# A change to a kernel

A Trainium2 kernel in raw Bass for eight cores. Each change is traced through the code before it is run; then its result is given, and at the end why.

## The inputs

From the reference program:

~~~python
kernel_name = 'mk_conv_seq_d2_conv_nchw192_9d1003'
~~~

The reference program's inputs, by name, type and shape, before any split over the cores:

~~~text
x: float32 [4, 192, 128, 128]
L0_conv_g1: float32 [192]
L0_conv_b1: float32 [192]
L0_conv_w_qkv: float32 [576, 192, 1, 1]
L0_conv_w_dw: float32 [576, 1, 3, 3]
L0_conv_temp: float32 [6, 1, 1]
L0_conv_w_head: float32 [6, 6, 3, 3]
L0_conv_w_proj: float32 [192, 192, 1, 1]
L0_conv_g2: float32 [192]
L0_conv_b2: float32 [192]
L0_conv_w_fc1: float32 [384, 192]
L0_conv_b_fc1: float32 [384]
L0_conv_w_fc2: float32 [192, 384]
L0_conv_b_fc2: float32 [192]
L0_conv_w_sa: float32 [1, 192, 3, 3]
L0_conv_b_sa: float32 [1]
L1_conv_ln_w: float32 [192]
L1_conv_ln_b: float32 [192]
L1_conv_in_proj_w: float32 [384, 192]
L1_conv_conv_w: float32 [192, 1, 3, 3]
L1_conv_conv_b: float32 [192]
L1_conv_x_proj_w: float32 [4, 20, 192]
L1_conv_dt_proj_w: float32 [4, 192, 12]
L1_conv_dt_proj_b: float32 [4, 192]
L1_conv_A_log: float32 [4, 192, 4]
L1_conv_Ds: float32 [4, 192]
L1_conv_out_norm_w: float32 [192]
L1_conv_out_norm_b: float32 [192]
L1_conv_out_proj_w: float32 [192, 192]
~~~

## The kernel

This version passes the check below. Parts that the changes do not touch are left out, as marked.

~~~python
import concourse.bass as bass
from concourse import mybir
from contextlib import ExitStack
import numpy as np
FP32 = mybir.dt.float32
BF16 = mybir.dt.bfloat16
FP32R = mybir.dt.float32r
ALU = mybir.AluOpType
ACT = mybir.ActivationFunctionType
AXX = mybir.AxisListType.X
B, C, HH, WW = 1, 192, 128, 128
CORES, IMAGES = 8, 4
L = HH * WW
P = 96
ROWS = 4
NPX = ROWS * WW
CHUNKS = HH // ROWS
# ... lines 18 to 23 left out
class Chunk:
    def __init__(self, b, j, i):
# ... lines 26 to 36 left out
        self.is_convolved = self.is_real or self.is_last
    def back(self, k):
        return Chunk(self.b, self.j, self.i - k)
# ... lines 40 to 52 left out
def attention_statistics(nc, d):
    with ExitStack() as ctx:
        def sb(name, shape, dt=FP32):
            return ctx.enter_context(nc.sbuf_tensor("a_" + name, shape, dt))
# ... lines 57 to 61 left out
        def sem(name):
            sems.append(nc.alloc_semaphore("a_" + name))
            return sems[-1]
# ... lines 65 to 67 left out
        ident = sb("ident", [P, P])
        ln_gb = sb("ln_gb", [P, 2, 2])
# ... lines 70 to 85 left out
        raw = [sb(f"raw{p}", [P, 4, ROWS + 2, WW + 2]) for p in range(2)]
        v_raw = [sb(f"v_raw{p}", [P, 2, NPX]) for p in range(2)]
        zeros = sb("zeros", [P, WW])
        prod = [sb(f"prod{i}", [P, ROWS, WW]) for i in range(PRODS)]
        qc = [sb(f"qc{p}", [P, 2, ROWS, WW]) for p in range(2)]
        kc = [sb(f"kc{p}", [P, 2, ROWS, WW]) for p in range(2)]
        k_squares = sb("k_squares", [P, ROWS, WW])
        k_sums = sb("k_sums", [P, 2, CHUNKS + 1])
        k_sum = sb("k_sum", [P, 2])
        qkt = sb("qkt", [128, ROWS, 2, 2, P])
# ... lines 96 to 111 left out
        acc_ps = [ps(f"acc_ps{h}", [P, ROWS, WW]) for h in range(3)]
# ... lines 113 to 143 left out
        raw_ready = sem("raw_ready")
        conv_seq = sem("conv_seq")
# ... lines 146 to 156 left out
        VTAPS, PTAPS, PSUMS, TURNS = 27, 9, 8, 4
        loads = [(ident, d["ident"][0:P, 0:P]), (wdw, d["wdw"]), (ln_gb, d["ln1_gb"]), (wqkv, d["wqkv"])]
# ... lines 159 to 165 left out
        def _(sp):
# ... lines 167 to 173 left out
            def store_v(k):
                sp.wait_ge(qkv_evac, k.q * 6 + 6)
                px = bass.ds((k.s * ROWS + 1) * WW, NPX)
# ... lines 177 to 201 left out
            for dst, src in loads:
# ... lines 203 to 217 left out
        def _(pool):
# ... lines 219 to 225 left out
            for p in range(2):
                nc.gpsimd.memset(raw[p][:, :, :, 0:1], 0.0)
                last = nc.gpsimd.memset(raw[p][:, :, :, WW + 1:WW + 2], 0.0)
# ... lines 229 to 240 left out
            def start(b):
                pool.wait_ge(zero_row_ready, 1)
                pool.wait_ge(img_done, b)
                clear(raw[0][:, :, 0:2, 1:WW + 1])
# ... lines 245 to 254 left out
            def step(k):
                if isinstance(k.j, int) and k.s == CHUNKS + 2:
                    pool.wait_ge(conv_seq, k.back(3).c * VTAPS)
                    pool.wait_ge(prod_ready, k.back(3).c * PTAPS)
                    clear(raw[0][:, :, 2:3, 1:WW + 1])
# ... lines 260 to 263 left out
                if k.back(3).is_convolved:
# ... lines 265 to 268 left out
        def _(dve):
            dve.wait_ge(bias_ready, 1)
            nc.vector.tensor_copy(qkv_bias[:], acc_ps[0][:, 0, 0:6]).then_inc(bias_taken, 1)
            def conv(k, lo, hi):
                if lo == 0:
                    dve.wait_ge(raw_ready, k.c + 1)
# ... lines 275 to 278 left out
                for t in range(lo, hi):
                    dy, dx = TAPS[t]
                    for n, (src, out) in enumerate(tiles):
                        window = raw[k.p][:, src, dy:dy + ROWS, dx:dx + WW]
                        w = wdw[:, src, t:t + 1]
                        if k.c or t:
                            dve.wait_ge(conv_seq, k.c * VTAPS + 3 * (t - 1) + n + 1)
                        if t == 0:
                            ins = nc.vector.tensor_scalar(acc_ps[n][:], window, w, None, ALU.mult)
                        else:
                            ins = nc.vector.scalar_tensor_tensor(out if t == 8 else acc_ps[n][:], window, w,
                                                                 acc_ps[n][:], ALU.mult, ALU.add)
                        ins.then_inc(conv_seq, 1)
# ... lines 292 to 296 left out
            def normalize(k):
# ... lines 298 to 302 left out
                for h in range(2):
                    last = nc.vector.scalar_tensor_tensor(x1[k.p][:, h], xc[k.p][:, h], ln_gb[:, h, 0:1], stat_ps[:],
                                                          ALU.mult, ALU.mult)
                last.then_inc(x1_ready, 1)
            def step(k):
# ... lines 308 to 310 left out
                if older.is_convolved:
# ... lines 312 to 314 left out
                if older.is_convolved:
                    conv(older, 6, 9)
            def prepare_head():
                dve.wait_ge(end_loaded, DMA * len(end_loads))
                for dx in range(3):
                    nc.vector.tensor_tensor(head_w[:, :, 3 * dx:3 * dx + 3, :], head_w[:, :, 3 * dx:3 * dx + 3, :],
                                            head_mask[:], ALU.mult).then_inc(v_prep, 1)
# ... lines 322 to 329 left out
            def end(b):
# ... lines 331 to 340 left out
                eye = ident[:].unsqueeze(1).broadcast_to([P, 2, P])
                after(link(nc.vector.reduce_sum(k_sum[:], k_sums[:], axis=AXX)))
                for h in range(2):
                    last = nc.vector.tensor_scalar(dk[:, h], ident[0:P, :], k_sum[:, h:h + 1], None, ALU.mult)
                link(last)
                dq_done = link(nc.vector.tensor_tensor(dq[:], gram_ps[:, :, 0:P], eye, ALU.mult))
# ... lines 347 to 364 left out
                for h in range(2):
                    last = nc.vector.tensor_scalar(gs[:, h], gs[:, h], nqs[:, h:h + 1], temp[:, h:h + 1],
                                                   ALU.mult, ALU.mult)
                k = link(last)
                after(k)
                k = link(nc.vector.tensor_tensor(s_pad[:, :, 1:HD + 1], gs[:], nks[:], ALU.mult))
# ... lines 371 to 373 left out
                link(nc.vector.tensor_scalar(mx[:], mx[:], -1.0, None, ALU.mult))
# ... lines 375 to 377 left out
                for h in range(2):
                    for j in range(3):
                        r = slice(32 * j, 32 * j + 32)
                        last = nc.vector.tensor_scalar(attn_bd[r, h, r], ex[r, h], sm[r, h:h + 1], None, ALU.mult)
# ... lines 382 to 388 left out
        def _(act):
            act.wait_ge(w_ready, 1)
            act.wait_ge(w_loaded, DMA * len(loads))
# ... lines 392 to 401 left out
            def rows_above(k):
# ... lines 403 to 405 left out
                act.wait_ge(conv_seq, k.back(1).c * VTAPS)
                act.wait_ge(prod_ready, k.back(1).c * PTAPS)
                act.wait_ge(raw_ready, k.c)
                nc.scalar.copy(raw[k.p][:, :, 0:2, 1:WW + 1],
                               raw[1 - k.p][:, :, ROWS:ROWS + 2, 1:WW + 1]).then_inc(carried, 1)
                if k.is_last:
                    act.wait_ge(zeros_ready, k.b * 2 + 2)
                    act.wait_ge(carried, (k.b + 1) * CHUNKS)
                    act.sem_inc(raw_ready, 1)
            def take_qkv(k, t):
                act.wait_ge(qkv_ready, k.q * 6 + t + 1)
                if t < 4:
                    nc.scalar.activation(raw[k.p][:, t, 2:ROWS + 2, 1:WW + 1],
# ... lines 419 to 424 left out
                if t == 3:
                    act.wait_ge(qkv_evac, k.q * 6 + 4)
                    act.wait_ge(carried, k.c)
                    act.sem_inc(raw_ready, 1)
# ... lines 429 to 433 left out
            def product(k, t):
                if t == 0:
                    act.wait_ge(raw_ready, k.c + 1)
# ... lines 437 to 440 left out
                nc.scalar.activation(prod[(k.c * PTAPS + t) % PRODS][:], raw[k.p][:, 1, dy:dy + ROWS, dx:dx + WW], ACT.Identity,
                                     scale=wdw[:, 1, t:t + 1], bias=consts[:, 1:2]).then_inc(prod_ready, 1)
            def square_k(k):
                act.wait_ge(conv_seq, (k.c + 1) * VTAPS)
                rows = slice(1 if k.is_first else 0, 1 if k.is_last else ROWS)
# ... lines 446 to 453 left out
            def step(k):
                newer, older, oldest = k.back(2), k.back(3), k.back(4)
                def products(lo, hi):
                    for n in range(lo, hi):
                        if older.is_convolved:
# ... lines 459 to 462 left out
                def turned_rows(i, of_k):
                    if oldest.is_convolved:
# ... lines 465 to 468 left out
                if newer.is_convolved:
# ... lines 470 to 488 left out
                if oldest.is_convolved:
# ... lines 490 to 504 left out
        def _(pe):
            pe.wait_ge(w_ready, 1)
            pe.wait_ge(w_loaded, DMA * len(loads))
            for t in range(6):
                for h in range(2):
                    last = nc.tensor.matmul(acc_ps[0][:, 0, t:t + 1], wqkv[:, h, t * P:(t + 1) * P], ln_gb[:, h, 1:2],
                                            start=(h == 0), stop=(h == 1))
            last.then_inc(bias_ready, 1)
            def turn(k, i, of_k):
                if of_k or i:
                    pe.wait_ge(conv_seq, (k.c + 1) * VTAPS)
                else:
                    pe.wait_ge(add_seq, (k.c + 1) * PSUMS)
                    pe.wait_ge(conv_seq, (k.c + 1) * VTAPS)
                pe.wait_ge(turn_evac, k.c * TURNS + 2 * i + of_k)
                source = kc if of_k else qc
                for r in range(2):
                    for h in range(2):
                        last = nc.tensor.transpose(turn_ps[:, r, h], source[k.p][:, h, 2 * i + r], ident[:])
                last.then_inc(turned, 1)
            def gram(k):
                pe.wait_ge(turn_evac, (k.c + 1) * TURNS)
                rows = range(1 if k.is_first else 0, 1 if k.is_last else ROWS)
# ... lines 528 to 548 left out
            def step(k):
# ... lines 550 to 554 left out
                def turn_rows(i, of_k):
                    if oldest.is_convolved:
# ... lines 557 to 567 left out
                if oldest.is_convolved:
# ... lines 569 to 589 left out
def attention_and_mlp(nc, d):
    with ExitStack() as ctx:
        def sb(name, shape, dt=FP32):
            return ctx.enter_context(nc.sbuf_tensor("b_" + name, shape, dt))
# ... lines 594 to 598 left out
        def sem(name):
            sems.append(nc.alloc_semaphore("b_" + name))
            return sems[-1]
        VTAPS, IN_DMAS = 18, 3
        mean_w = sb("mean_w", [P, P])
        ln_gb = sb("ln_gb", [P, 2, 2])
# ... lines 605 to 617 left out
        raw = [sb(f"raw{p}", [P, 2, ROWS + 2, WW + 2]) for p in range(2)]
        v = [sb(f"v{p}", [P, 2, ROWS, WW]) for p in range(2)]
# ... lines 620 to 635 left out
        acc_ps = [ps(f"acc_ps{h}", [P, ROWS, WW]) for h in range(2)]
# ... lines 637 to 648 left out
        conv_seq = sem("conv_seq")
# ... lines 650 to 673 left out
        loads = [(ln_gb, d["ln2_gb"]), (ln1_gb, d["ln1_gb"]), (w1, d["w1"]), (b1, d["b1"]), (w2, d["w2"]), (b2, d["b2"]), (wsa, d["wsa"]), (wdw, d["wdw"])]
# ... lines 675 to 685 left out
            def back(self, k):
                return Turn(self.j, self.i - k, self.b)
# ... lines 688 to 702 left out
        def _(sp):
            def load(b, s, p, waits=True):
# ... lines 705 to 708 left out
                rows = bass.ds(s * NPX, (ROWS + 2) * WW)
                for h in range(2):
                    sp.dma_start(raw[p][:, h, :, 1:WW + 1],
# ... lines 712 to 718 left out
            def store_taps(b, s, p):
                sp.wait_ge(taps_copied, b * CHUNKS + s + 1)
                sp.dma_start(planes[b, :, bass.ds(s * ROWS + 1, ROWS), 1:WW + 1],
# ... lines 722 to 750 left out
            for dst, src in loads:
# ... lines 752 to 766 left out
        def _(pool):
# ... lines 768 to 770 left out
            for p in range(2):
                nc.gpsimd.memset(raw[p][:, :, :, 0:1], 0.0)
                nc.gpsimd.memset(raw[p][:, :, :, WW + 1:WW + 2], 0.0)
# ... lines 774 to 808 left out
        def _(dve):
            dve.wait_ge(w_loaded, DMA * len(loads))
# ... lines 811 to 813 left out
            for h in range(2):
                last = nc.vector.tensor_scalar(w1[:, h], w1[:, h], ln_gb[:, h, 0:1], None, ALU.mult)
# ... lines 816 to 838 left out
            def normalize(k):
# ... lines 840 to 844 left out
                nc.vector.tensor_tensor(xg[k.p][:], xn[k.p][:], r, ALU.mult).then_inc(xg_done, 1)
            def conv(k, lo, hi):
                if not k.is_real:
                    return
                for t in range(lo, hi):
                    dy, dx = TAPS[t]
                    for h in range(2):
                        window = raw[k.p][:, h, dy:dy + ROWS, dx:dx + WW]
                        w = wdw[:, 4 + h, t:t + 1]
                        if k.q or t:
                            dve.wait_ge(conv_seq, k.q * VTAPS + 2 * (t - 1) + h + 1)
                        if t == 0:
                            dve.wait_ge(xv_loaded[k.p], (k.pairs + 1) * IN_DMAS * DMA)
                            ins = nc.vector.tensor_scalar(acc_ps[h][:], window, w, None, ALU.mult)
                        else:
                            if t == 8 and k.q >= 2:
                                dve.wait_ge(o_ready, k.q - 1)
                            ins = nc.vector.scalar_tensor_tensor(v[k.p][:, h] if t == 8 else acc_ps[h][:], window, w,
                                                                 acc_ps[h][:], ALU.mult, ALU.add)
                        ins.then_inc(conv_seq, 1)
# ... lines 865 to 884 left out
        def _(act):
            act.wait_ge(w_ready, 1)
            act.wait_ge(w_loaded, DMA * len(loads))
# ... lines 888 to 937 left out
        def _(pe):
            pe.wait_ge(w_ready, 1)
            pe.wait_ge(w_loaded, DMA * len(loads))
            for t in range(3):
                for h in range(2):
                    last = nc.tensor.matmul(mlp_ps[0][:, t:t + 1], w1[:, h, 128 * t:128 * t + 128], ln_gb[:, h, 1:2],
# ... lines 944 to 964 left out
            def attend(k):
                pe.wait_ge(mt_loaded, (k.b + 1) * DMA)
                pe.wait_ge(conv_seq, (k.q + 1) * VTAPS)
# ... lines 968 to 1010 left out
DIRS, RANK, STATES = 4, 12, 4
NDT, NBC = DIRS * RANK, DIRS * 2 * STATES
def gate_and_scan_inputs(nc, d):
    with ExitStack() as ctx:
        def sb(name, shape, dt=FP32):
            return ctx.enter_context(nc.sbuf_tensor("c_" + name, shape, dt))
        def ps(name, shape):
            return ctx.enter_context(nc.psum_tensor("c_" + name, shape, FP32))
        sems = []
        ctx.callback(nc.all_engine_barrier)
        ctx.callback(nc.clear_and_free_semaphores, sems)
        def sem(name):
            sems.append(nc.alloc_semaphore("c_" + name))
            return sems[-1]
        mean_w = sb("mean_w", [P, P])
        ones = sb("ones", [P, P])
        ln_gb = sb("ln_gb", [P, 2, 2])
        w_in = sb("w_in", [P, 2, 2 * C])
        cw = sb("cw", [P, 2, 9])
        cb = sb("cb", [P, 2])
        w_x = sb("w_x", [P, 2, NDT + NBC])
        b_sa = sb("b_sa", [P, 1])
        consts = sb("consts", [P, 2])
        b_half = sb("b_half", [P, 1])
        bias_in = sb("bias_in", [P, 4])
        x2 = [sb(f"x2{p}", [P, 2, NPX]) for p in range(2)]
        y = [sb(f"y{p}", [P, 2, NPX]) for p in range(2)]
        taps = [sb(f"taps{p}", [P, NPX]) for p in range(2)]
        gate = sb("gate", [P, NPX])
        x4 = [sb(f"x4{p}", [P, 2, NPX]) for p in range(2)]
        xn = [sb(f"xn{p}", [P, 2, NPX]) for p in range(2)]
        xg = [sb(f"xg{p}", [P, 2, NPX]) for p in range(2)]
        x4_sum = sb("x4_sum", [P, NPX])
        sq = sb("sq", [P, 2, NPX])
        sq_sum = sb("sq_sum", [P, NPX])
        prod = [sb(f"prod{p}", [P, 2, ROWS, WW]) for p in range(2)]
# ... lines 1047 to 1052 stand in the diff
        xd = [sb(f"xd{p}", [NDT + NBC, NPX]) for p in range(2)]
        u_back = [sb(f"u_back{p}", [P, ROWS, WW]) for p in range(2)]
        gate_ps = ps("gate_ps", [P, NPX])
        mean_ps = ps("mean_ps", [P, NPX])
        stat_ps = ps("stat_ps", [P, NPX])
        xz_ps = [ps(f"xz_ps{t}", [P, NPX]) for t in range(2)]
        acc_ps = [ps(f"acc_ps{h}", [P, ROWS, WW]) for h in range(2)]
        xd_ps = ps("xd_ps", [P, NPX])
        w_loaded = sem("w_loaded")
        w_ready = sem("w_ready")
        in_loaded = [sem(f"in_loaded{p}") for p in range(2)]
        x4_stored = [sem(f"x4_stored{p}") for p in range(2)]
        z_stored = [sem(f"z_stored{p}") for p in range(2)]
        u_stored = [sem(f"u_stored{p}") for p in range(2)]
        bias_ready = sem("bias_ready")
        w_folded = sem("w_folded")
        x4_summed = sem("x4_summed")
        sq_summed = sem("sq_summed")
        prod_ready = sem("prod_ready")
        tail_added = sem("tail_added")
        gate_sum = sem("gate_sum")
        tanh_ready = sem("tanh_ready")
        gate_ready = sem("gate_ready")
        gated = sem("gated")
        x4_ready = sem("x4_ready")
        mu_ready = sem("mu_ready")
        xc_ready = sem("xc_ready")
        sq_ready = sem("sq_ready")
        var_ready = sem("var_ready")
        ln_done = sem("ln_done")
        r_ready = sem("r_ready")
        xg_ready = sem("xg_ready")
        xz_ready = sem("xz_ready")
        x_evac = sem("x_evac")
        z_ready = sem("z_ready")
        zero_row_ready = sem("zero_row_ready")
        zeros_ready = sem("zeros_ready")
# ... lines 1090 to 1105 stand in the diff
        @block.sync
        def _(sp):
            for dst, src in loads:
                sp.dma_start(dst[:], src).then_inc(w_loaded, DMA)
            def load(k, waits=True):
                b, s, p = k.b, k.s, k.p
                if waits:
                    sp.wait_ge(x4_ready, k.q - 1)
                    sp.wait_ge(gate_sum, k.q - 1)
                px = bass.ds(s * NPX, NPX)
                for dy in range(3):
                    view = d["planes"][b, 3 * dy * PLANE:3 * dy * PLANE + 3 * (PLANE + 1)].rearrange("(t n) -> t n", t=3)
                    rows = view[:, bass.ds((s * ROWS + dy) * (WW + 2), ROWS * (WW + 2))]
                    rows = rows.rearrange("t (r c) -> t r c", c=WW + 2)[:, :, 0:WW]
                    sp.dma_start(taps[p][3 * dy:3 * dy + 3, :].rearrange("t (r w) -> t r w", w=WW),
                                 rows).then_inc(in_loaded[p], DMA)
                sp.dma_start(y[p][:], yv[b, :, :, px]).then_inc(in_loaded[p], DMA)
                sp.dma_start(x2[p][:], x2v[b, :, :, px]).then_inc(in_loaded[p], DMA)
            def store_x4(k):
                sp.wait_ge(x4_ready, k.q + 1)
                sp.dma_start(x4v[k.b, :, :, bass.ds(k.s * NPX, NPX)], x4[k.p][:]).then_inc(x4_stored[k.p], DMA)
            def store_z(k):
                sp.wait_ge(z_ready, k.q * 2 + 2)
                sp.dma_start(zv[k.b, :, :, bass.ds(k.s * NPX, NPX)], sz[k.p][:]).then_inc(z_stored[k.p], DMA)
            def store_u(k):
                lo, hi = 1 if k.is_first else 0, 1 if k.is_last else ROWS
                b, p = k.b, k.p
                sp.wait_ge(u_ready, k.c + 1)
                px = bass.ds(k.s * NPX + (lo - 1) * WW, (hi - lo) * WW)
                own = slice(lo * WW, hi * WW)
                sp.dma_start(uv[b, :, :, px], u[p][:, :, lo:hi, :].rearrange("p h r w -> p h (r w)")).then_inc(u_stored[p], DMA)
                sp.wait_ge(u_turned, k.c + 1)
                last = L - (k.s * NPX + (lo - 1) * WW)
                sp.dma_start(d["u_reversed"][:, last - (hi - lo) * WW:last],
                             u_back[p][LANES - P:P, ROWS - hi:ROWS - lo, :].rearrange("c r w -> c (r w)")).then_inc(u_stored[p], DMA)
                sp.wait_ge(xd_evac, k.c + 1)
                sp.dma_start(d["dts"][:, b, :, px], xd[p][0:NDT, own]).then_inc(u_stored[p], DMA)
                sp.dma_start(d["bc"][:, b, :, px], xd[p][NDT:NDT + NBC, own]).then_inc(u_stored[p], DMA)
            def step(k, following=None):
                if k.is_real:
                    if k.s < OWN:
# ... lines 1147 to 1149 left out
                if 0 <= k.back(2).s < OWN:
                    store_z(k.back(2))
                if k.back(5).is_convolved:
                    store_u(k.back(5))
            def image(b, more):
                for i in range(6):
                    step(Chunk(b, 0, i), Chunk(b, 0, i + 2))
                for j in range(3, CHUNKS // 2 - 1):
                    step(Chunk(b, j, 0), Chunk(b, j, 2))
                    step(Chunk(b, j, 1), Chunk(b, j, 3))
                for i in range(2):
                    step(Chunk(b, 0, CHUNKS - 2 + i), Chunk(b + 1, 0, i) if more else None)
                for i in range(LATE + 1):
                    step(Chunk(b, 0, CHUNKS + i))
            sp.wait_ge(w_ready, 1)
            for i in range(2):
                load(Chunk(0, 0, i), waits=False)
            image(0, False)
            for p in range(2):
                sp.wait_ge(x4_stored[p], DMA * OWN // 2)
                sp.wait_ge(z_stored[p], DMA * OWN // 2)
                sp.wait_ge(u_stored[p], DMA * U_DMAS * B * (CHUNKS // 2 + 1 - p))
        @block.gpsimd
        def _(pool):
            nc.gpsimd.memset(mean_w[:], 1.0 / C)
            nc.gpsimd.memset(ones[:], 1.0)
            for p in range(2):
                nc.gpsimd.memset(taps[p][:], 0.0)
            nc.gpsimd.memset(consts[:, 0:1], LN_EPS)
            nc.gpsimd.memset(consts[:, 1:2], 0.0)
            nc.gpsimd.memset(zeros[:], 0.0).then_inc(zero_row_ready, 1)
            for p in range(2):
                nc.gpsimd.memset(raw[p][:, :, :, 0:1], 0.0)
                last = nc.gpsimd.memset(raw[p][:, :, :, WW + 1:WW + 2], 0.0)
            last.then_inc(w_ready, 1)
            def clear(rows):
                z = zeros[:, None, None, :].to_broadcast(rows.shape)
# ... lines 1187 to 1193 stand in the diff
                pool.wait_ge(u_stored[k.p], k.c_pairs * U_DMAS * DMA)
                nc.gpsimd.tensor_copy(u_back[k.p][:].rearrange("c r w -> c (r w)")[:, ::-1],
                                      u[k.p][:, 1].rearrange("c r w -> c (r w)")).then_inc(u_turned, 1)
            def sum_squares(k):
                pool.wait_ge(sq_ready, k.q + 1)
                pool.wait_ge(var_ready, k.q)
                nc.gpsimd.tensor_tensor(sq_sum[:], sq[:, 0], sq[:, 1], ALU.add).then_inc(sq_summed, 1)
            def times_gate(k):
                pool.wait_ge(gate_ready, k.q + 1)
                pool.wait_ge(in_loaded[k.p], (k.pairs + 1) * IN_DMAS * DMA)
                g = gate[:].unsqueeze(1).broadcast_to([P, 2, NPX])
                nc.gpsimd.tensor_tensor(y[k.p][:], y[k.p][:], g, ALU.mult).then_inc(gated, 1)
            def add_gated(k):
                pool.wait_ge(x4_stored[k.p], min(k.pairs, OWN // 2) * DMA)
                if k.q >= 2:
                    pool.wait_ge(xc_ready, k.q - 1)
                pool.wait_ge(gated, k.q + 1)
                nc.gpsimd.tensor_tensor(x4[k.p][:], x2[k.p][:], y[k.p][:], ALU.add).then_inc(x4_ready, 1)
                pool.wait_ge(x4_ready, k.q + 1)
                pool.wait_ge(mu_ready, k.q)
                nc.gpsimd.tensor_tensor(x4_sum[:], x4[k.p][:, 0], x4[k.p][:, 1], ALU.add).then_inc(x4_summed, 1)
# ... lines 1215 to 1225 stand in the diff
                    add_last_tap(k.back(4))
                if k.is_real:
                    times_gate(k)
                if k.back(1).is_real:
                    sum_squares(k.back(1))
                if k.is_real:
                    add_gated(k)
                if k.back(5).is_convolved:
                    turn_u(k.back(5))
            image_loop(pool, step, LATE + 1)
        @block.vector
        def _(dve):
            dve.wait_ge(w_loaded, DMA * len(loads))
            dve.wait_ge(w_ready, 1)
            dve.wait_ge(bias_ready, 1)
# ... lines 1241 to 1246 stand in the diff
                for i in range(lo, hi):
# ... lines 1248 to 1257 stand in the diff
                        ins = nc.vector.scalar_tensor_tensor(acc_ps[h][:], window, w, acc_ps[h][:], ALU.mult, ALU.add)
                    else:
                        if h == 0 and k.c >= 2:
                            dve.wait_ge(u_ready, k.c - 1)
                        ins = nc.vector.scalar_tensor_tensor(acc[k.p][:, h], window, w, acc_ps[h][:], ALU.mult, ALU.add)
                    ins.then_inc(conv_seq, 1)
            def center(k):
                dve.wait_ge(mu_ready, k.q + 1)
                dve.wait_ge(x4_ready, k.q + 1)
                dve.wait_ge(xg_ready, k.q)
                mu = mean_ps[:].unsqueeze(1).broadcast_to([P, 2, NPX])
                nc.vector.tensor_tensor(xn[k.p][:], x4[k.p][:], mu, ALU.subtract).then_inc(xc_ready, 1)
            def normalize(k):
                dve.wait_ge(r_ready, k.q + 1)
                dve.wait_ge(xc_ready, k.q + 1)
                if k.q >= 2:
                    dve.wait_ge(xz_ready, projected(k.q - 1))
                r = stat_ps[:].unsqueeze(1).broadcast_to([P, 2, NPX])
                nc.vector.tensor_tensor(xg[k.p][:], xn[k.p][:], r, ALU.mult).then_inc(xg_ready, 1)
            def gate_of(k):
                dve.wait_ge(tanh_ready, k.q + 1)
                dve.wait_ge(gated, k.q)
                nc.vector.tensor_scalar(gate[:], gate_ps[:], 0.5, 0.5, ALU.mult, ALU.add).then_inc(gate_ready, 1)
            def step(k):
                now, older = k.back(1), k.back(3)
                if now.is_real:
                    center(now)
                if k.is_real:
                    gate_of(k)
                if older.is_convolved:
                    conv(older, 0, 13)
                if now.is_real:
                    normalize(now)
                if older.is_convolved:
                    conv(older, 13, 16)
            image_loop(dve, step, LATE - 1)
        @block.scalar
        def _(act):
            act.wait_ge(w_ready, 1)
            act.wait_ge(w_loaded, DMA * len(loads))
            act.wait_ge(w_folded, 1)
            def square(k):
                act.wait_ge(xc_ready, k.q + 1)
                act.wait_ge(sq_summed, k.q)
                nc.scalar.activation(sq[:], xn[k.p][:], ACT.Square).then_inc(sq_ready, 1)
            def tanh_of(k):
                act.wait_ge(gate_sum, k.q + 1)
                nc.scalar.activation(gate_ps[:], gate_ps[:], ACT.Tanh, scale=0.5, bias=b_half[:]).then_inc(tanh_ready, 1)
            def deviation(k):
                nc.scalar.preload_act_table_set("natural_log_exp_and_others")
                act.wait_ge(var_ready, k.q + 1)
                nc.scalar.activation(log_var[:], stat_ps[:], ACT.Ln, bias=consts[:, 0:1]).then_inc(ln_done, 1)
                act.wait_ge(ln_done, k.q + 1)
                nc.scalar.activation(stat_ps[:], log_var[:], ACT.Exp, scale=-0.5, bias=consts[:, 1:2]).then_inc(r_ready, 1)
            def rows_above(k):
# ... lines 1313 to 1319 stand in the diff
                               raw[1 - k.p][:, :, ROWS:ROWS + 2, 1:WW + 1]).then_inc(carried, 1)
                if k.is_last:
                    act.wait_ge(zeros_ready, k.b * 2 + 2)
                    act.wait_ge(carried, (k.b + 1) * CHUNKS)
                    act.sem_inc(raw_ready, 1)
            def take_x(k):
                for t in range(2):
                    act.wait_ge(xz_ready, projected(k.q) + t + 1)
                    nc.scalar.activation(raw[k.p][:, t, 2:ROWS + 2, 1:WW + 1],
                                         xz_ps[t][:].rearrange("p (r w) -> p r w", w=WW), ACT.Identity,
                                         bias=bias_in[:, t:t + 1]).then_inc(x_evac, 1)
                act.wait_ge(x_evac, k.q * 2 + 2)
                act.sem_inc(raw_ready, 1)
            def last_tap(k):
                act.wait_ge(raw_ready, k.c + 1)
                act.wait_ge(tail_added, k.c if k.is_first else k.c - 1)
                dy, dx = TAPS[8]
                for h in range(2):
                    last = nc.scalar.activation(prod[k.p][:, h], raw[k.p][:, h, dy:dy + ROWS, dx:dx + WW], ACT.Identity,
                                                scale=cw[:, h, 8:9], bias=consts[:, 1:2])
                last.then_inc(prod_ready, 1)
            def silu_u(k):
                act.wait_ge(tail_added, k.c + 1)
                act.wait_ge(u_stored[k.p], k.c_pairs * U_DMAS * DMA)
                for h in range(2):
                    last = nc.scalar.activation(u[k.p][:, h], acc[k.p][:, h], ACT.Silu, bias=cb[:, h:h + 1])
                last.then_inc(u_ready, 1)
            def silu_z(k):
                act.wait_ge(z_stored[k.p], k.pairs * DMA)
                for t in range(2):
                    act.wait_ge(xz_ready, projected(k.q) + t + 3)
                    nc.scalar.activation(sz[k.p][:, t], xz_ps[t][:], ACT.Silu,
                                         bias=bias_in[:, 2 + t:3 + t]).then_inc(z_ready, 1)
            def take_xd(k):
                act.wait_ge(xd_ready, k.c + 1)
                act.wait_ge(u_stored[k.p], k.c_pairs * U_DMAS * DMA)
                nc.scalar.copy(xd[k.p][:], xd_ps[0:NDT + NBC, :]).then_inc(xd_evac, 1)
            def step(k):
                if k.is_first:
                    nc.scalar.preload_act_table_set("silu_and_others")
                    tanh_of(k)
                if k.back(1).is_real:
                    square(k.back(1))
                if k.back(2).is_convolved:
                    rows_above(k.back(2))
                if k.back(3).is_convolved:
                    last_tap(k.back(3))
                if k.back(2).is_real:
                    take_x(k.back(2))
                if k.back(1).is_real:
                    deviation(k.back(1))
                nc.scalar.preload_act_table_set("silu_and_others")
                if k.back(-1).is_real:
                    tanh_of(k.back(-1))
                if k.back(4).is_convolved:
                    silu_u(k.back(4))
                if 0 <= k.back(2).s < OWN:
                    silu_z(k.back(2))
                if k.back(4).is_convolved:
                    take_xd(k.back(4))
            image_loop(act, step, LATE, out=2)
        @block.tensor
        def _(pe):
            pe.wait_ge(w_ready, 1)
            pe.wait_ge(w_loaded, DMA * len(loads))
            for t in range(4):
                for h in range(2):
                    last = nc.tensor.matmul(xd_ps[0:P, t:t + 1], w_in[:, h, P * t:P * t + P], ln_gb[:, h, 1:2],
# ... lines 1388 to 1393 stand in the diff
                    if t < 2:
                        pe.wait_ge(z_ready, 2 * min(k.q, OWN) - 1 + t) if k.q else None
                        pe.wait_ge(x_evac, k.q * 2 - 1 + t) if k.q else None
                    else:
                        pe.wait_ge(x_evac, k.q * 2 + t - 1)
                    for h in range(2):
                        last = nc.tensor.matmul(xz_ps[t % 2][:], w_in[:, h, P * t:P * t + P], xg[k.p][:, h],
                                                start=(h == 0), stop=(h == 1))
                    last.then_inc(xz_ready, 1)
            def sum_taps(k):
                pe.wait_ge(in_loaded[k.p], (k.pairs + 1) * IN_DMAS * DMA)
                pe.wait_ge(gate_ready, k.q)
                nc.tensor.matmul(gate_ps[:], ones[:], taps[k.p][:], start=True, stop=True).then_inc(gate_sum, 1)
            def mean(k):
                pe.wait_ge(x4_summed, k.q + 1)
                pe.wait_ge(xc_ready, k.q)
                nc.tensor.matmul(mean_ps[:], mean_w[:], x4_sum[:], start=True, stop=True).then_inc(mu_ready, 1)
            def variance(k):
                pe.wait_ge(sq_summed, k.q + 1)
                pe.wait_ge(xg_ready, k.q)
                nc.tensor.matmul(stat_ps[:], mean_w[:], sq_sum[:], start=True, stop=True).then_inc(var_ready, 1)
            def x_proj(k):
                pe.wait_ge(u_ready, k.c + 1)
                pe.wait_ge(xd_evac, k.c)
                for h in range(2):
                    last = nc.tensor.matmul(xd_ps[0:NDT + NBC, :], w_x[:, h], u[k.p][:, h].rearrange("p r w -> p (r w)"),
                                            start=(h == 0), stop=(h == 1))
                last.then_inc(xd_ready, 1)
# ... lines 1422 to 1427 stand in the diff
                    variance(k.back(1))
                if k.back(-1).is_real:
                    sum_taps(k.back(-1))
                if 0 <= k.back(2).s < OWN:
                    project(k.back(2), (2, 3))
                if k.is_real:
                    mean(k)
                if k.back(4).is_convolved:
                    x_proj(k.back(4))
            image_loop(pe, step, LATE, out=2)
SPLIT = 1024
SEGMENTS = 4
ORDER_ROWS = 2 * 2 * STATES
def split_and_turn(nc, d):
    with ExitStack() as ctx:
        def sb(name, shape, dt=FP32):
            return ctx.enter_context(nc.sbuf_tensor("t_" + name, shape, dt))
        sems = []
        ctx.callback(nc.all_engine_barrier)
        ctx.callback(nc.clear_and_free_semaphores, sems)
        def sem(name):
            sems.append(nc.alloc_semaphore("t_" + name))
            return sems[-1]
        STRETCH = L // SEGMENTS
        STEPS = STRETCH // SPLIT
        BY_COL = SEGMENTS * ORDER_ROWS
        STRIP = WW // SEGMENTS
        STEP_COLS = SPLIT // HH
        rows = sb("rows", [2 * BY_COL, STRETCH])
        flat = sb("flat", [2 * BY_COL, STRETCH])
        rest = sb("rest", [2 * BY_COL, STRETCH])
        parts = sb("parts", [2 * BY_COL, 3, STRETCH], BF16)
        dts = sb("dts", [SEGMENTS * 2 * RANK, STRETCH])
        turned_dts = sb("turned_dts", [SEGMENTS * 2 * RANK, STRETCH])
        rows_loaded = sem("rows_loaded")
# ... lines 1463 to 1543 left out
LANES = 128
# ... lines 1545 to 1551 left out
class Unit:
# ... lines 1553 to 1577 left out
    def of_y(self, x):
# ... lines 1579 to 1581 left out
        return x[:].rearrange("p (w h) -> p h w", h=OUT_H)[:, k * ROWS:(k + 1) * ROWS, :]
# ... lines 1583 to 1610 left out
def selective_scans(nc, d):
    with ExitStack() as ctx:
        def sb(name, shape, dt=FP32):
            return ctx.enter_context(nc.sbuf_tensor("d_" + name, shape, dt))
# ... lines 1615 to 1619 left out
        def sem(name):
            sems.append(nc.alloc_semaphore("d_" + name))
            return sems[-1]
# ... lines 1623 to 1631 left out
        ident = sb("ident", [LANES, LANES])
# ... lines 1633 to 1668 left out
        raw_ready = sem("raw_ready")
# ... lines 1670 to 1702 left out
        def final(n):
            rows = slice(n * ROWS, (n + 1) * ROWS)
# ... lines 1705 to 1713 left out
        def _(sp):
            sp.dma_start(ident[:], d["ident"]).then_inc(ident_loaded, DMA)
# ... lines 1716 to 1749 left out
            for x in ALL:
                if x.n == TILE_START:
                    sp.wait_ge(raw_ready, TILE_START)
# ... lines 1753 to 1759 left out
                if not x.columns and x.row + ROW_DEPTH < len(row_units):
                    sp.wait_ge(b_ready, (x.n + 1) * STATES)
                    sp.wait_ge(raw_ready, x.n + 1)
# ... lines 1763 to 1774 left out
        def _(pool):
# ... lines 1776 to 1785 left out
            def times_u(x):
# ... lines 1787 to 1790 left out
                nc.gpsimd.tensor_tensor(x.shaped(du[x.p][:]), x.shaped(dt[x.p][:]), x.of_u(u),
                                        ALU.mult).then_inc(du_ready, 1)
            def times_c(x, q):
# ... lines 1794 to 1798 left out
                for i, (lanes, first_row) in enumerate(x.halves):
# ... lines 1800 to 1807 left out
                    nc.gpsimd.tensor_tensor(c, states, c, ALU.mult).then_inc(hc_ready, 1)
# ... lines 1809 to 1834 left out
        def _(dve):
# ... lines 1836 to 1843 left out
            def times_b(x, q):
# ... lines 1845 to 1847 left out
                nc.vector.tensor_tensor(b_ps[:, n], b_ps[:, n], du[x.p][:].unsqueeze(1).broadcast_to([LANES, 2, UNIT]),
                                        ALU.mult).then_inc(dbu_ready, 1)
            def scan(x, n):
# ... lines 1851 to 1859 left out
                nc.vector.tensor_tensor_scan(x.run(h[x.p][:, n]), x.run(da[x.p][:, n]), x.run(b_ps[:, n]), initial,
                                             ALU.mult, ALU.add).then_inc(scanned, 1)
            def begin_y(x):
                if x.o == 0 and x.has_y:
# ... lines 1864 to 1866 left out
                    nc.vector.scalar_tensor_tensor(x.of_y(y)[on], x.as_y(x.of_u(u))[on], skip_sum[on],
                                                   x.as_y(y_ps[:])[on], ALU.mult, ALU.add).then_inc(y_begun, 1)
# ... lines 1869 to 1875 left out
            def start(t):
# ... lines 1877 to 1881 left out
                nc.vector.tensor_scalar(a[:], a[:], RATE_MAX, -1.0, ALU.min, ALU.mult).then_inc(a_ready, 1)
# ... lines 1883 to 1911 left out
        def _(act):
            act.wait_ge(const_ready, 1)
            nc.scalar.preload_act_table_set("natural_log_exp_and_others")
            def e_of(x):
                act.wait_ge(raw_ready, x.n + 1)
# ... lines 1917 to 1980 left out
        def _(pe):
# ... lines 1982 to 1990 left out
            def raw_dt(x):
# ... lines 1992 to 2001 left out
                last.then_inc(raw_ready, 1)
# ... lines 2003 to 2023 left out
            def spread_c(x, q):
# ... lines 2025 to 2030 left out
                for n in range(2):
                    for i, source in enumerate(x.sources):
                        if x.columns:
                            last = spread(out[:, n], x, source, STATES + 2 * q + n, x.halves[i][1])
                        elif not x.both or source[0] == x.y_lanes:
                            last = spread(out[:, n], x, source, STATES + 2 * q + n)
                last.then_inc(c_ready, 1)
            def sum_y(x, q):
# ... lines 2039 to 2041 left out
                if q == 0:
                    pe.wait_ge(y_begun, x.begun)
                    pe.wait_ge(y_added, x.added)
                    if x.o and x.columns:
                        nc.tensor.matmul(out, ident[:], x.of_y(y), start=True, stop=False)
                pe.wait_ge(hc_ready, x.products + (q + 1) * len(x.halves))
                for n in range(2):
                    state = 2 * q + n
                    last = nc.tensor.matmul(out, ident[:], hc_of(x)[:, state],
                                            start=(state == 0 and not (x.o and x.columns)), stop=(state == STATES - 1))
                last.then_inc(y_summed, 1)
            def sum_final(n):
# ... lines 2054 to 2059 left out
                for i, way in enumerate(final(n)):
                    last = nc.tensor.matmul(out, ident[:, BOTH_WAYS * i:BOTH_WAYS * (i + 1)], way, start=(i == 0), stop=(i == 1))
# ... lines 2062 to 2089 left out
def output_projection(nc, d, stored):
    with ExitStack() as ctx:
        def sb(name, shape, dt=FP32):
            return ctx.enter_context(nc.sbuf_tensor("e_" + name, shape, dt))
# ... lines 2094 to 2098 left out
        def sem(name):
            sems.append(nc.alloc_semaphore("e_" + name))
            return sems[-1]
        mean_w = sb("mean_w", [P, P])
        ln_gb = sb("ln_gb", [P, 2, 2])
# ... lines 2104 to 2134 left out
        CHUNKS = HH // ROWS // 2
        TOTAL = B * CHUNKS
        loads = [(ln_gb, d["ln4_gb"]), (w_out, d["w_out"])]
# ... lines 2138 to 2146 left out
            def back(self, k):
                return Chunk(self.j, self.i - k)
# ... lines 2149 to 2158 left out
        def _(sp):
            for dst, src in loads:
# ... lines 2161 to 2172 left out
            def turn(b, j, i, more):
                store(b, j * DEEP + i, i)
                for load, ahead in ((load_zx, DEEP), (load_y, 2 * DEEP - 1)):
# ... lines 2176 to 2178 left out
                    elif more:
# ... lines 2180 to 2215 left out
        def _(dve):
            dve.wait_ge(w_loaded, DMA * len(loads))
# ... lines 2218 to 2223 left out
            def scale(k):
                dve.wait_ge(r_ready, k.q + 1)
                dve.wait_ge(yc_ready, k.q + 1)
                for h in range(2):
                    last = nc.vector.scalar_tensor_tensor(yn[k.p][:, h], yn[k.p][:, h], ln_gb[:, h, 0:1],
                                                          rstd[:, 1, :], ALU.mult, ALU.mult)
# ... lines 2230 to 2235 left out
            def times_z(k):
# ... lines 2237 to 2240 left out
                for h in range(2):
                    last = nc.vector.scalar_tensor_tensor(yz[k.p][:, h], yn[k.p][:, h], ln_gb[:, h, 1:2],
                                                          sz[k.p][:, h], ALU.add, ALU.mult)
# ... lines 2244 to 2275 left out
        def _(pe):
            pe.wait_ge(w_ready, 1)
            pe.wait_ge(w_loaded, DMA * len(loads))
# ... lines 2279 to 2306 left out
def layout(inputs):
    a = {k: np.asarray(v) for k, v in inputs.items()}
    C, P = 192, 96
# ... lines 2310 to 2313 left out
    out["ident"] = np.eye(128, dtype=np.float32)
# ... lines 2315 to 2330 left out
    out["ln3_gb"] = halves(np.stack([a["L1_conv_ln_w"], a["L1_conv_ln_b"]], -1))
    out["w_in"] = halves(a["L1_conv_in_proj_w"].T)
    out["cw"] = np.ascontiguousarray(a["L1_conv_conv_w"].reshape(2, P, 9).swapaxes(0, 1))
    out["cb"] = np.ascontiguousarray(a["L1_conv_conv_b"].reshape(2, P).T)
    out["b_sa"] = np.repeat(a["L0_conv_b_sa"].reshape(1, 1), P, 0)
    xp = a["L1_conv_x_proj_w"]
    xp = np.concatenate([xp[:, :12].reshape(48, C), xp[:, 12:].reshape(32, C)], 0)
    out["w_x"] = halves(xp.T)
# ... lines 2339 to 2421 left out
~~~

## The check

Each version is built for the chip and then run in the instruction-level simulator with its race detector on. The run must end, and the outputs must be finite and agree with the reference within bounds. A version can fail by a data race, a semaphore race, a deadlock, NaN or inf, wrong values, a read of memory that it has not written, or a refusal by the build. The simulator fills memory that was never written with NaN and refuses most reads of bytes that still belong to an earlier tile.

## Change 1, to the kernel above

~~~diff
--- before.py
+++ after.py
@@ -1047,6 +1047,8 @@
         log_var = sb("log_var", [P, NPX])
         raw = [sb(f"raw{p}", [P, 2, ROWS + 2, WW + 2]) for p in range(2)]
         zeros = sb("zeros", [P, WW])
+        ident = sb("ident", [P, P])
+        first_tap = sb("first_tap", [P, 2, P])
         acc = [sb(f"acc{p}", [P, 2, ROWS, WW]) for p in range(2)]
         sz = [sb(f"sz{p}", [P, 2, NPX]) for p in range(2)]
         u = [sb(f"u{p}", [P, 2, ROWS, WW]) for p in range(2)]
@@ -1090,16 +1092,18 @@
         carried = sem("carried")
         raw_ready = sem("raw_ready")
         conv_seq = sem("conv_seq")
+        conv_begun = sem("conv_begun")
         u_ready = sem("u_ready")
         u_turned = sem("u_turned")
         xd_ready = sem("xd_ready")
         xd_evac = sem("xd_evac")
         IN_DMAS, U_DMAS = 5, 4
-        VTAPS = 16
-        loads = [(ln_gb, d["ln3_gb"]), (w_in, d["w_in"]), (cw, d["cw"]), (cb, d["cb"]), (w_x, d["w_x"]), (b_sa, d["b_sa"])]
+        loads = [(ident, d["ident"][0:P, 0:P]), (ln_gb, d["ln3_gb"]), (w_in, d["w_in"]), (cw, d["cw"]), (cb, d["cb"]), (w_x, d["w_x"]), (b_sa, d["b_sa"])]
         x2v, yv, x4v, zv, uv = (d[k].rearrange("b (h p) n -> b p h n", h=2) for k in ("x2", "y", "x4", "sz", "u"))
         LATE = 5
         OWN = CHUNKS // 2
+        def convolved(c):
+            return 16 * min(c, OWN) + 14 * max(c - OWN, 0)
         def projected(q):
             return 4 * min(q, OWN) + 2 * max(q - OWN, 0)
         block = ctx.enter_context(nc.Block())
@@ -1187,7 +1191,7 @@
                 nc.gpsimd.tensor_tensor(rows, z, z, ALU.add).then_inc(zeros_ready, 1)
             def add_last_tap(k):
                 pool.wait_ge(prod_ready, k.c + 1)
-                pool.wait_ge(conv_seq, k.c * VTAPS + VTAPS)
+                pool.wait_ge(conv_seq, convolved(k.c + 1))
                 nc.gpsimd.tensor_tensor(acc[k.p][:], acc[k.p][:], prod[k.p][:], ALU.add).then_inc(tail_added, 1)
             def turn_u(k):
                 pool.wait_ge(u_ready, k.c + 1)
@@ -1215,11 +1219,11 @@
             def step(k):
                 if k.is_first:
                     pool.wait_ge(zero_row_ready, 1)
-                    pool.wait_ge(conv_seq, k.c * VTAPS)
+                    pool.wait_ge(conv_seq, convolved(k.c))
                     pool.wait_ge(prod_ready, k.c)
                     clear(raw[0][:, :, 0:2, 1:WW + 1])
                 if isinstance(k.j, int) and k.s == CHUNKS + 2:
-                    pool.wait_ge(conv_seq, k.back(3).c * VTAPS)
+                    pool.wait_ge(conv_seq, convolved(k.back(3).c))
                     pool.wait_ge(prod_ready, k.back(3).c)
                     clear(raw[0][:, :, 2:3, 1:WW + 1])
                 if k.back(4).is_convolved:
@@ -1241,6 +1245,7 @@
             nc.vector.tensor_copy(bias_in[:], xd_ps[0:P, 0:4])
             nc.vector.tensor_scalar(b_half[:], b_sa[:], 0.5, None, ALU.mult)
             for h in range(2):
+                nc.vector.tensor_scalar(first_tap[:, h], ident[:], cw[:, h, 0:1], None, ALU.mult)
                 last = nc.vector.tensor_scalar(w_in[:, h], w_in[:, h], ln_gb[:, h, 0:1], None, ALU.mult)
             last.then_inc(w_folded, 1)
             def conv(k, lo, hi):
@@ -1248,10 +1253,14 @@
                     (dy, dx), h, t = TAPS[i // 2], i % 2, i // 2
                     window = raw[k.p][:, h, dy:dy + ROWS, dx:dx + WW]
                     w = cw[:, h, t:t + 1]
+                    if t == 0 and k.s >= OWN:
+                        continue
                     if i == 0:
                         dve.wait_ge(raw_ready, k.c + 1)
-                    if k.c or t:
-                        dve.wait_ge(conv_seq, k.c * VTAPS + i - 1)
+                    if t == 1 and k.s >= OWN:
+                        dve.wait_ge(conv_begun, 2 * (k.c - OWN) + h + 1)
+                    elif k.c or t:
+                        dve.wait_ge(conv_seq, convolved(k.c) - (2 if k.s >= OWN else 0) + i - 1)
                     if t == 0:
                         ins = nc.vector.tensor_scalar(acc_ps[h][:], window, w, None, ALU.mult)
                     elif t < 7:
@@ -1313,7 +1322,7 @@
                 if k.is_first:
                     act.wait_ge(zeros_ready, k.b * 2 + 1)
                     return
-                act.wait_ge(conv_seq, k.back(1).c * VTAPS)
+                act.wait_ge(conv_seq, convolved(k.back(1).c))
                 act.wait_ge(prod_ready, k.back(1).c)
                 act.wait_ge(raw_ready, k.c)
                 nc.scalar.copy(raw[k.p][:, :, 0:2, 1:WW + 1],
@@ -1388,6 +1397,12 @@
                                             start=(h == 0), stop=(h == 1))
             last.then_inc(bias_ready, 1)
             pe.wait_ge(w_folded, 1)
+            def start_conv(k):
+                pe.wait_ge(raw_ready, k.c + 1)
+                pe.wait_ge(conv_seq, convolved(k.c))
+                for h in range(2):
+                    nc.tensor.matmul(acc_ps[h][:], first_tap[:, h], raw[k.p][:, h, 0:ROWS, 0:WW],
+                                     start=True, stop=True).then_inc(conv_begun, 1)
             def project(k, outs):
                 pe.wait_ge(xg_ready, k.q + 1)
                 for t in outs:
@@ -1422,6 +1437,8 @@
             def step(k):
                 if k.is_first:
                     sum_taps(k)
+                if k.back(3).is_convolved and k.back(3).s >= OWN:
+                    start_conv(k.back(3))
                 if k.back(2).is_real:
                     project(k.back(2), (0, 1))
                 if k.back(1).is_real:
~~~

### Trace

1. The diff, hunk by hunk.
 - SBUF: new `ident` [96,96] and `first_tap` [96,2,96].
 - Semaphores and constants: new `conv_begun`; `VTAPS` goes; `loads` gains `ident`; new `convolved(c)` = 16·min(c,16) + 14·max(c−16,0).
 - Pool: `add_last_tap` and the two clears wait on `convolved(...)`.
 - DVE setup: writes `first_tap[:, h]` from `ident` and `cw`.
 - DVE `conv`: skips tap 0 for s ≥ 16; tap 1 waits on `conv_begun`; the other thresholds are recomputed.
 - ACT `rows_above`: waits on `convolved`.
 - PE: new `start_conv` writes `acc_ps[0]` and `acc_ps[1]` from `raw`, called near the top of the step for chunks with s ≥ 16.

2. Counts. `CHUNKS` = 32, `OWN` = 16, B = 1, so c = s; convolved chunks are c = 0..32. A chunk below 16 issues i = 0..15, 16 increments. From 16 on it issues i = 2..15, 14 increments. convolved(16) = 256, convolved(17) = 270, convolved(32) = 480, end value 494. `conv_begun` ends at 2·17 = 34. All match.

3. DVE thresholds. For c = 5, i = 4: 80 + 3 = 83, which is i = 2 finished (80+3). For c = 16, i = 4: 256 − 2 + 3 = 257; i = 2 is increment 257, right. i = 15: 256 − 2 + 14 = 268; i = 13 is increment 256 + 12 = 268, right. For i = 2 and 3: `conv_begun` ≥ 1 and ≥ 2, one per matmul. For c = 32: ≥ 33 and ≥ 34. The split `conv(older, 0, 13)` and `conv(older, 13, 16)` leaves these counts alone.

4. Is the DVE's lost `raw_ready` wait a hole? The `continue` precedes `if i == 0`, so the DVE no longer waits on `raw_ready` from chunk 16. PE runs `pe.wait_ge(raw_ready, k.c + 1)` before the matmul whose completion raises `conv_begun`, and i = 2 waits for that. ACT's writes to `raw` reach the DVE through PE. The i = 3 read waits for the second matmul. Closed.

5. `acc_ps` reuse. `start_conv(16)` waits for `conv_seq` ≥ 256, so chunk 15's i = 14 and 15, the last readers of both banks, are finished. For c = 17 it is 270, all of chunk 16. While the h = 1 matmul writes bank `acc_ps[1]`, the DVE may run i = 2 on `acc_ps[0]`, another bank. The DVE's first touch of `acc_ps[1]` is i = 3, after `conv_begun` of h = 1. The Trainium skill's PSUM page makes two engines on one bank and quadrant an error; no pair overlaps here. The eight `ps` tensors are unchanged, each one bank.

6. Is `raw` overwritten while PE reads it? `rows_above(k)` waits `convolved(k.c − 1)`: chunk k−2, the last on this parity, is complete including i = 3, which waited for both matmuls. `take_x(k)` follows on ACT. For k = 18: convolved(17) = 270, all of chunk 16, matmuls included. Pool's clear of row 2 at s = 34 waits convolved(31) = 466, so chunk 30 is done with `raw[0]`. Closed transitively.

7. Last chunk. `rows_above` for chunk 32 waits `zeros_ready` 2 and `carried` 32 and then raises `raw_ready` to 33. PE's `start_conv(32)` at step 35 waits 33 and 480. Rows 0..3 of `raw[0]` are carried rows, the cleared row and an old row of chunk 30, all written. The diagonal product sums over 96 partitions, so one NaN would spread; column 0 is memset, columns 1..127 come from `take_x`, the copy or the clear. No unwritten element enters. The body of `image_loop` is left out, but PE runs with `LATE` = 5 and `x_proj` needs step 36, beyond 35.

8. Deadlock between the new PE wait and the DVE. At step X+3 PE needs `raw_ready` X+1 from ACT step X+2 (`take_x(X)`), whose `xz_ready` comes from PE step X+2. It also needs the DVE's end of step X+2. That contains:
 - `center(X+1)`, on `mean(X+1)`, PE step X+1;
 - `gate_of(X+2)`, on `tanh_of` in ACT step X+1 after `sum_taps` in PE step X+1;
 - `conv(X−1)`, on `conv_begun` from the top of PE step X+2;
 - `normalize(X+1)`, on ACT `deviation(X+1)` and PE `variance(X+1)`, both in step X+2;
 - `u_ready` ≥ X−2, from ACT step X+1.
 ACT before `take_x(X)` needs `tail_added` X−2, Pool step X+1. Pool step X+2's `times_gate(X+2)` needs `gate_of(X+2)`, issued before that step's DVE conv. None waits on PE step X+3. The DVE's step X+3 conv then finds `start_conv(X)` first in PE's step, before `project(X+1)`, which uses DVE step X+2's `xg`. No cycle.

9. Setup. `ident` is loaded on `w_loaded`; both the DVE wait and the PE wait use `len(loads)`, now 7. `first_tap` is written before `last.then_inc(w_folded, 1)` on the DVE, whose queue the Trainium skill's PSUM page calls strict FIFO. The increment sits on the later `w_in` write to other bytes, h = 1. `w_in[:, 0]` and `b_half` reach PE and ACT by the same increment, so `first_tap` has that order too. PE waits `w_folded` 1 before any `start_conv`. `cw` is not modified. The DVE inputs all start at partition 0, so no quadrant mismatch arises.

10. Values. `first_tap[:, h]` = diag(`cw[:, h, 0]`); lhsT.T @ rhs scales each channel by its own weight. The window is hard-coded at rows 0:4, columns 0:128, tap (0,0). The contents of `TAPS` are left out, but `cw` is the flattened 3×3 kernel, and entry 0 of a 3×3 enumeration by rows or columns is (0,0). The matmul is fp32 like its neighbours. `start=True` overwrites, so the stale accumulator cannot leak in; later DVE taps add to PSUM by ALU rather than by accumulation bits.

11. Legality. Stationary [96,96], moving [96,4,128] with row pitch 130, output [96,4,128] = 512 fp32, exactly one bank. Operands are in SBUF, output in PSUM. SBUF growth is 384 + 768 bytes per partition on about 117 KiB; small. `convolved` uses `min` on the chunk number, as `projected` does on `k.q`, with Python integers. No printed use of `VTAPS` remains in this function. Semaphores: `conv_begun` is raised only by PE and `raw_ready` only by ACT, so the new waits are each met by one engine's ordered increments.

12. Weighing. No fault was found. The riskiest new access is PE's read of `raw[k.p]` against ACT's refill two chunks later. It closes through `dve.wait_ge(conv_begun, 2 * (k.c - OWN) + h + 1)` and ACT's `act.wait_ge(conv_seq, convolved(k.back(1).c))`. What remains uncertain is the unprinted `TAPS` and `image_loop`. The forecast is a pass.

Verdict before the run: it passes the check (chance of passing: 91 in 100).

### Result

The version passed the check. It also gave the right result on a Trainium2 chip.

## Why change 1 passed

A near version failed with a semaphore race:

~~~text
SemaphoreRace: DVE (I-15428) waits for semaphore $139 c_conv_seq >= 258, which can be met by PE (I-17700) (incremented it to 258) and also by DVE (I-15426) (incremented it to 259): on hardware the wait may pass after either.
~~~

From that version to this one (the hunks that bear on the fault; 3 others are left out):

~~~diff
--- before.py
+++ after.py
@@ -1093,4 +1093,5 @@
         raw_ready = sem("raw_ready")
         conv_seq = sem("conv_seq")
+        conv_begun = sem("conv_begun")
         u_ready = sem("u_ready")
         u_turned = sem("u_turned")
@@ -1098,9 +1099,10 @@
         xd_evac = sem("xd_evac")
         IN_DMAS, U_DMAS = 5, 4
-        VTAPS = 16
         loads = [(ident, d["ident"][0:P, 0:P]), (ln_gb, d["ln3_gb"]), (w_in, d["w_in"]), (cw, d["cw"]), (cb, d["cb"]), (w_x, d["w_x"]), (b_sa, d["b_sa"])]
         x2v, yv, x4v, zv, uv = (d[k].rearrange("b (h p) n -> b p h n", h=2) for k in ("x2", "y", "x4", "sz", "u"))
         LATE = 5
         OWN = CHUNKS // 2
+        def convolved(c):
+            return 16 * min(c, OWN) + 14 * max(c - OWN, 0)
         def projected(q):
             return 4 * min(q, OWN) + 2 * max(q - OWN, 0)
@@ -1256,6 +1258,8 @@
                     if i == 0:
                         dve.wait_ge(raw_ready, k.c + 1)
-                    if k.c or t:
-                        dve.wait_ge(conv_seq, k.c * VTAPS + i - 1)
+                    if t == 1 and k.s >= OWN:
+                        dve.wait_ge(conv_begun, 2 * (k.c - OWN) + h + 1)
+                    elif k.c or t:
+                        dve.wait_ge(conv_seq, convolved(k.c) - (2 if k.s >= OWN else 0) + i - 1)
                     if t == 0:
                         ins = nc.vector.tensor_scalar(acc_ps[h][:], window, w, None, ALU.mult)
@@ -1396,8 +1400,8 @@
             def start_conv(k):
                 pe.wait_ge(raw_ready, k.c + 1)
-                pe.wait_ge(conv_seq, k.c * VTAPS)
+                pe.wait_ge(conv_seq, convolved(k.c))
                 for h in range(2):
                     nc.tensor.matmul(acc_ps[h][:], first_tap[:, h], raw[k.p][:, h, 0:ROWS, 0:WW],
-                                     start=True, stop=True).then_inc(conv_seq, 1)
+                                     start=True, stop=True).then_inc(conv_begun, 1)
             def project(k, outs):
                 pe.wait_ge(xg_ready, k.q + 1)
~~~

The weakest place is the hand-over of `acc_ps[1]` from PE's tap 0 to the DVE's tap 1. The DVE starts on `acc_ps[0]` once the first matmul ends, while the second matmul may still be writing `acc_ps[1]`.

The near version counted PE's matmuls and the DVE's taps on one `conv_seq`. For chunk 16 the base was 16·16 = 256. The DVE's i = 2 waited for 257 (first matmul) and i = 3 for 256 + 3 − 1 = 258. In the reported run PE's second matmul raised it to 258 and the DVE's preceding instruction to 259. Nothing orders those two increments, so i = 2 could supply the 258. Then i = 3 would read and write `acc_ps[1]` with the matmul unfinished. The message states the semaphore race; that it was i = 3 follows from the counts.

Here `start_conv` raises only `conv_begun`, and the DVE waits `dve.wait_ge(conv_begun, 2 * (k.c - OWN) + h + 1)`: 1 and 2 for chunk 16, 33 and 34 for chunk 32. Only PE raises it, and the Trainium skill's TensorE page has matmuls complete in program order. `conv_seq` is left to the DVE, with 14 increments per late chunk, which `convolved` counts. The rule, for a `>=` wait that the engine does not yet know to be met and increments of 1, as here: an increment that a wait does not count must be ordered after that wait or after the increments that it counts.

The trace in hindsight. Steps 3, 4 and 5 decided it: exact counts, the wait per matmul, and separate banks. Step 11 named the risk the near version ran into: "the new waits are each met by one engine's ordered increments".

One number is false. Step 11's "about 117 KiB" recounts to 115,904 bytes (113.2 KiB) before the change and 117,056 after; nothing rested on it.

Step 10 guessed tap 0 is (0,0) with `TAPS` left out; steps 7 and 8 leaned on the unprinted `image_loop`. The correct outputs settle the tap offset, and the completed run the deadlock doubt. Step 9 inferred `first_tap`'s order by likeness to `w_in[:, 0]`; the chip result agrees but is no proof of the order.

To carry over. When part of an accumulation moves to another engine, check whether both engines raise one semaphore and an increment that a wait on it does not count is ordered neither after that wait nor after the increments it counts, and if so give the new producer its own semaphore. Then recount every threshold on the old one for the chunks that now raise it fewer times.
